# A change to a kernel

A Trainium2 kernel in raw Bass. Each change is traced through the code before it is run; then its result is given, and at the end why.

## The inputs

From the reference program:

~~~python
kernel_name = 'mk_adaln_d1_jaxref_r8_ba6dca'
_drawn_inputs = setup_inputs
def setup_inputs(seed: int=0):
    np.random.seed(seed)
    _w = jnp.asarray
    def _L0_attn_setup():
        import jax, jax.numpy as jnp
        import numpy as np
        DIM = 256
        HIDDEN = 256
        HEADS = 4
        HD = HIDDEN // HEADS
        EPS = 1e-06
        BATCH = 4
        SEQ = 256
        key = jax.random.key(seed)
        k0, k1, k2, k3 = jax.random.split(key, 4)
        s = 0.02
        x = jax.random.normal(k0, (BATCH, SEQ, DIM), dtype=jnp.float32)
        W_in = jax.random.normal(k1, (HIDDEN, DIM), dtype=jnp.float32) * s
        W_gate = jax.random.normal(k2, (4 * HIDDEN, HIDDEN), dtype=jnp.float32) * s
        b_gate = jnp.zeros((4 * HIDDEN,), dtype=jnp.float32)
        rms_w = jnp.ones((HD,), dtype=jnp.float32)
        W_out = jax.random.normal(k3, (DIM, HIDDEN), dtype=jnp.float32) * s
        return {'x': x, 'W_in': W_in, 'W_gate': W_gate, 'b_gate': b_gate, 'rms_w': rms_w, 'W_out': W_out}
    _L0_attn_in = _L0_attn_setup()
    def _L0_ffn_setup():
        import jax, jax.numpy as jnp
        import numpy as np
        H, I, E, TOP_K = (256, 176, 16, 6)
        IS = 352
        NORM_TOPK_PROB = False
        def _silu_and_mul(gate_up):
            d = gate_up.shape[-1] // 2
            g, u = (gate_up[..., :d], gate_up[..., d:])
            return jax.nn.silu(g) * u
        key = jax.random.key(seed)
        ks = jax.random.split(key, 6)
        s = 0.02
        return {'x': jax.random.normal(ks[0], (1, 256, H), jnp.float32), 'gate_w': jax.random.normal(ks[1], (E, H), jnp.float32) * s, 'w1': jax.random.normal(ks[2], (E, 2 * I, H), jnp.float32) * s, 'w2': jax.random.normal(ks[3], (E, H, I), jnp.float32) * s, 'shared_w1': jax.random.normal(ks[4], (2 * IS, H), jnp.float32) * s, 'shared_w2': jax.random.normal(ks[5], (H, IS), jnp.float32) * s}
    _L0_ffn_in = _L0_ffn_setup()
    _L0_c = _w((lambda *s: np.random.randn(*s).astype(np.float32) * 0.05)(4, 256))
    _L0_wmod = _w((lambda *s: np.random.randn(*s).astype(np.float32) * 0.05)(256, 6 * 256) * 256 ** (-0.5))
    _d = {'L0_attn_x': _L0_attn_in['x'], 'L0_attn_W_in': _L0_attn_in['W_in'], 'L0_attn_W_gate': _L0_attn_in['W_gate'], 'L0_attn_b_gate': _L0_attn_in['b_gate'], 'L0_attn_rms_w': _L0_attn_in['rms_w'], 'L0_attn_W_out': _L0_attn_in['W_out'], 'L0_ffn_gate_w': _L0_ffn_in['gate_w'], 'L0_ffn_w1': _L0_ffn_in['w1'], 'L0_ffn_w2': _L0_ffn_in['w2'], 'L0_ffn_shared_w1': _L0_ffn_in['shared_w1'], 'L0_ffn_shared_w2': _L0_ffn_in['shared_w2'], 'L0_c': _L0_c, 'L0_wmod': _L0_wmod}
    _x0 = _d['L0_attn_x']
    _d['L0_attn_x'] = jax.random.normal(jax.random.fold_in(jax.random.key(seed), 1), (4, 512, 256), dtype=_x0.dtype)
    del _x0
    return _d
def setup_inputs(seed=0):
    import zlib
    import numpy as np
    out = dict(_drawn_inputs(seed))
    spreads = {'L0_attn_b_gate': (0.0, 0.321), 'L0_attn_rms_w': (1.0, 0.6)}
    factors = {'L0_attn_W_in': 4.051,
     'L0_attn_W_gate': 3.961,
     'L0_ffn_gate_w': 8.0,
     'L0_ffn_w1': 8.0,
     'L0_ffn_w2': 8.0,
     'L0_ffn_shared_w1': 8.0,
     'L0_ffn_shared_w2': 8.0}
    for name, (base, spread) in spreads.items():
        noise = np.random.default_rng([zlib.crc32(name.encode()), seed]).standard_normal(out[name].shape)
        drawn = base * np.exp(spread * noise) if base else spread * noise
        out[name] = jnp.asarray(drawn.astype(out[name].dtype))
    for name, factor in factors.items():
        out[name] = (out[name] * factor).astype(out[name].dtype)
    return out
~~~

## The kernel

This version passes the check below. Parts that the changes do not touch are left out, as marked.

~~~python
from contextlib import ExitStack
import numpy as np
import concourse.bass as bass
from concourse import mybir
F32 = mybir.dt.float32
F32R = mybir.dt.float32r
I32 = mybir.dt.int32
ALU = mybir.AluOpType
ACT = mybir.ActivationFunctionType
AX = mybir.AxisListType
P = 128
BATCH, SEQ, DIM = 4, 512, 256
HEADS, HEAD_DIM = 4, 64
EXPERTS, EXPERT_HIDDEN, TOP_K = 16, 176, 6
SHARED_HIDDEN = 352
LN_EPS, RMS_EPS, GATE_FLOOR = 1e-5, 1e-6, 0.25
KT = DIM // P
TT = SEQ // P
GATE_C, GATE_I, GATE_F, GATE_O = range(4)
REFERENCE_GATES = (3, 0, 1, 2)
HEADS_PER_TILE = P // HEAD_DIM
SHARED_SLOTS = -(-SHARED_HIDDEN // P)
ROUTED_SLOTS = EXPERTS * EXPERT_HIDDEN // P
SLOTS = SHARED_SLOTS + ROUTED_SLOTS
UP_COLS = KT * 2 * P
SLOT_COLS = UP_COLS + DIM
SHIFT_A, SCALE_A, GAIN_A, SHIFT_B, SCALE_B, GAIN_B = range(6)
MODS = 6
MAX8 = 8
BIG_PROB = 2.0
RSQRT_SEED = float(0x5F3759DF)
DOWN_LAG = 2
ROUTING_RING = 4
DOWN_RING = 4
X_RING = 3
STAGING_SLOT = SLOTS - KT * (MODS + 4) * DIM // SLOT_COLS - 1
class Engine:
    def __init__(self, counts):
        self.steps, self.counts, self.waited = [], counts, {}
    def wait(self, *marks):
        for sem, value in marks:
            if self.waited.get(id(sem), 0) < value:
                self.waited[id(sem)] = value
                self.steps.append(lambda e, s=sem, v=value: e.wait_ge(s, v))
    def do(self, step, sem=None, by=1):
        if sem is None:
            self.steps.append(step)
            return None
        self.counts[id(sem)] = self.counts.get(id(sem), 0) + by
        self.steps.append(lambda e: step(e).then_inc(sem, by))
        return (sem, self.counts[id(sem)])
    def play(self, e):
        for step in self.steps:
            step(e)
def adaln_program(nc, x_in, w_in, w_gate_t, b_gate, rms_w, w_out_t, router_t, shared_w, routed_w,
                  cond_t, w_mod, out):
    ctx = ExitStack()
    with ctx:
        def sb(name, shape, dt=F32):
            return ctx.enter_context(nc.sbuf_tensor(name, shape, dt))
        def sem(name):
            return ctx.enter_context(nc.semaphore(name))
        routing_dram = nc.dram_tensor("routing_dram", [BATCH, EXPERTS, SEQ], F32, kind="Internal").ap()
# ... lines 64 to 77 left out
        mod = sb("mod", [P, MODS, KT, BATCH])
# ... lines 79 to 81 left out
        h_hi = [sb(f"h_hi{i}", [P, KT, SEQ], F32R) for i in range(2)]
        h_lo = [sb(f"h_lo{i}", [P, KT, SEQ], F32R) for i in range(2)]
# ... lines 84 to 88 left out
        h_full = gate_i
# ... lines 90 to 102 left out
        ln_in = sb("ln_in", [P, TT])
        ln_seed = sb("ln_seed", [P, TT], I32)
        ln_y = sb("ln_y", [P, TT], I32)
        ln_t = sb("ln_t", [P, TT])
        NORMS = KT * TT * HEADS_PER_TILE
        rms_in = sb("rms_in", [P, NORMS])
        rms_seed = sb("rms_seed", [P, NORMS], I32)
        rms_y = sb("rms_y", [P, NORMS], I32)
        rms_t = sb("rms_t", [P, NORMS])
# ... lines 112 to 116 left out
        PADDED = EXPERTS + MAX8 - TOP_K
# ... lines 118 to 130 left out
        def bank(name):
            return ctx.enter_context(nc.psum_tensor(name, [P, SEQ], F32))
        pre = [bank(f"pre{i}") for i in range(2)]
# ... lines 134 to 137 left out
        sp, pe, act, dve, pool = (Engine(counts) for _ in range(5))
# ... lines 139 to 141 left out
        W_PARTS = [(0, 1), (1, 3), (3, 7), (7, 12), (12, STAGING_SLOT), (STAGING_SLOT, SLOTS)]
# ... lines 143 to 146 left out
        s_const, s_setup_act, s_setup_dve, s_setup_pe = (sem(n) for n in (
            "s_const", "s_setup_act", "s_setup_dve", "s_setup_pe"))
        s_prep_pe, s_prep_act, s_prep_dve, s_prep_pool = (sem(n) for n in (
            "s_prep_pe", "s_prep_act", "s_prep_dve", "s_prep_pool"))
# ... lines 151 to 153 left out
        s_tanh, s_silu, s_routed, s_act, s_act_hi, s_act_lo = (sem(n) for n in (
            "s_tanh", "s_silu", "s_routed", "s_act", "s_act_hi", "s_act_lo"))
        def split_products(dst, pairs, sem_=None):
            last, n = None, 0
            for (a_hi, a_lo), (b_hi, b_lo) in pairs:
                for a, b in ((a_hi, b_hi), (a_hi, b_lo), (a_lo, b_hi)):
                    n += 1
                    first, end = n == 1, n == 3 * len(pairs)
                    last = pe.do(lambda e, a=a, b=b, f=first, l=end: e.matmul(dst, a, b, start=f, stop=l),
                                 sem_ if end else None)
            return last
        def load(queue, dst, src, sem_):
            return queue.do(lambda e: e.dma_start(dst, src), sem_, 16)
        x_in_rows = x_in.rearrange("b (t p) d -> b p t d", p=P)
# ... lines 168 to 170 left out
        FIRST_MODS = (SCALE_A + 1) * DIM
# ... lines 172 to 182 left out
        def load_slots(i):
            a, b = W_PARTS[i]
            src = shared_w[:, a:b, :] if b <= SHARED_SLOTS else routed_w[:, a - SHARED_SLOTS:b - SHARED_SLOTS, :]
            mark = load(sp, w_slots[:, a:b, :], src, s_w[i])
            for s in range(a, b):
                w_loaded[s] = mark
        for i in range(2):
            load_slots(i)
        x_loaded[1] = load(sp, x_rows[1][:, :, :], x_in_rows[1], s_x[1])
        for i in range(2, len(W_PARTS) - 1):
            load_slots(i)
        x_loaded[2] = load(sp, x_rows[2][:, :, :], x_in_rows[2], s_x[2])
        pool.do(lambda e: e.memset(ident[:, :], 0.0), s_const)
        pool.do(lambda e: e.memset(head_mean[:, :], 0.0), s_const)
        zeroed = pool.do(lambda e: e.memset(probs[:, :, EXPERTS:PADDED], BIG_PROB), s_const)
        pool.wait(zeroed)
        consts_in = pool.do(lambda e: e.affine_select(out=ident[:, :], in_=ident[:, :], compare_op=ALU.not_equal, fill=1.0,
                                          base=0, pattern=[[-1, P]], channel_multiplier=1), s_const)
        for h in range(HEADS_PER_TILE):
            pool.wait(consts_in)
            consts_in = pool.do(lambda e, h=h: e.memset(
                head_mean[h * HEAD_DIM:(h + 1) * HEAD_DIM, h:h + 1], 1.0 / HEAD_DIM), s_const)
        pool.wait(consts_in)
        act.wait(cond_in)
        m = act.do(lambda e: e.activation(cond_tanh[:, :, :], cond[:, :, :], ACT.Tanh, scale=0.5), s_setup_act)
        dve.wait(m)
        silu2 = dve.do(lambda e: e.scalar_tensor_tensor(
            out=cond_silu[:, :, :], in0=cond_tanh[:, :, :], scalar=1.0, in1=cond[:, :, :],
            op0=ALU.add, op1=ALU.mult), s_setup_dve)
        pe.wait(silu2, consts_in)
        mod_ps = sum_ps[0][:, 0:MODS * KT * BATCH]
        def modulation(first, last):
            for n in range(first * KT, last * KT):
                for k in range(KT):
                    m = pe.do(lambda e, n=n, k=k: e.matmul(
                        mod_ps[:, n * BATCH:(n + 1) * BATCH], w_mod_raw[:, k, n * P:(n + 1) * P],
                        cond_silu[:, k, :], start=k == 0, stop=k == KT - 1), s_setup_pe)
            dve.wait(m)
            m = dve.do(lambda e: e.tensor_scalar(
                mod[:, first:last], mod_ps[:, first * KT * BATCH:last * KT * BATCH].rearrange(
                    "p (m k b) -> p m k b", m=last - first, k=KT), 0.5, None, ALU.mult), s_setup_dve)
            dve.wait(m)
            return m
        def one_plus(i):
            m = dve.do(lambda e: e.tensor_scalar(mod[:, i], mod[:, i], 1.0, None, ALU.add), s_setup_dve)
            dve.wait(m)
            return m
        def floored_gain(i):
            m = dve.do(lambda e: e.tensor_scalar(gain_sign[:, :, :], mod[:, i], 0.0, 2.0, ALU.is_ge, ALU.mult),
                       s_setup_dve)
            dve.wait(m)
            m = dve.do(lambda e: e.tensor_scalar(gain_sign[:, :, :], gain_sign[:, :, :], -1.0, None, ALU.add),
                       s_setup_dve)
            dve.wait(m)
            m = dve.do(lambda e: e.tensor_tensor(gain_abs[:, :, :], mod[:, i], gain_sign[:, :, :], ALU.mult),
                       s_setup_dve)
            dve.wait(m)
            m = dve.do(lambda e: e.tensor_scalar(gain_abs[:, :, :], gain_abs[:, :, :], GATE_FLOOR, 0.5,
                                                 ALU.max, ALU.mult), s_setup_dve)
            dve.wait(m)
            m = dve.do(lambda e: e.tensor_tensor(mod[:, i], gain_abs[:, :, :], gain_sign[:, :, :], ALU.mult),
                       s_setup_dve)
            dve.wait(m)
            return m
        pe.wait(first_mods_in)
        modulation(SHIFT_A, SCALE_A + 1)
        first_mods_ready = one_plus(SCALE_A)
        dve.wait(small_in)
        bias_ready = dve.do(lambda e: e.tensor_scalar(half_bias[:, :], gate_bias[:, :], 0.5, None, ALU.mult),
                            s_setup_dve)
        w_gates_ready = {}
        combined_ps = [gate_ps[0], gate_ps[1], up_ps[0], up_ps[1]]
        def combine_weights():
            pe.wait(w_in_in, w_gate_in)
            for n, (half, k) in enumerate((half, k) for half in range(2) for k in range(KT)):
                cols = slice(half * SEQ, (half + 1) * SEQ)
                for kk in range(KT):
                    m = pe.do(lambda e, n=n, k=k, kk=kk, cols=cols: e.matmul(
                        combined_ps[n][:, :], w_in_raw[:, kk, k * P:(k + 1) * P], w_gate_raw[:, kk, cols],
                        start=kk == 0, stop=kk == KT - 1), s_setup_pe)
                act.wait(m)
                hi = act.do(lambda e, n=n, k=k, cols=cols: e.copy(w_gates_hi[:, k, cols], combined_ps[n][:, :]),
                            s_setup_act)
                dve.wait(hi)
                w_gates_ready[half] = dve.do(lambda e, n=n, k=k, cols=cols: e.tensor_tensor(
                    w_gates_lo[:, k, cols], combined_ps[n][:, :], w_gates_hi[:, k, cols].bitcast(F32),
                    ALU.subtract), s_setup_dve)
        def other_setup():
            pe.wait(other_mods_in)
            modulation(GAIN_A, MODS)
            m = one_plus(SCALE_B)
            for i in (GAIN_A, GAIN_B):
                m = floored_gain(i)
            sp.wait(m)
            load_slots(len(W_PARTS) - 1)
            return m
        act.wait(w_out_in)
        hi = act.do(lambda e: e.copy(w_out_hi[:, :, :], w_out_raw), s_setup_act)
        pool.wait(hi)
        w_out_ready = pool.do(lambda e: e.tensor_tensor(
            w_out_lo[:, :, :], w_out_raw, w_out_hi[:, :, :].bitcast(F32), ALU.subtract), s_const)
        pre_free = [[], []]
        def rsqrt(value, seed, y, tmp, sem_):
            yf = y.bitcast(F32)
            m = dve.do(lambda e: e.tensor_scalar(seed, value.bitcast(I32), 1, None, ALU.logical_shift_right), sem_)
            dve.wait(m)
            m = dve.do(lambda e: e.tensor_scalar(y, seed, -1.0, RSQRT_SEED, ALU.mult, ALU.add), sem_)
            for _ in range(3):
                dve.wait(m)
                m = dve.do(lambda e: e.tensor_tensor(tmp, value, yf, ALU.mult), sem_)
                dve.wait(m)
                m = dve.do(lambda e: e.scalar_tensor_tensor(out=tmp, in0=tmp, scalar=-0.5, in1=yf,
                                                            op0=ALU.mult, op1=ALU.mult), sem_)
                dve.wait(m)
                m = dve.do(lambda e: e.scalar_tensor_tensor(out=yf, in0=tmp, scalar=1.5, in1=yf,
                                                            op0=ALU.add, op1=ALU.mult), sem_)
            dve.wait(m)
            return m
        def norm_rows(rows, ready):
            dve.wait(*ready)
            for t in range(TT):
                m = dve.do(lambda e, t=t: e.bn_stats(stats[:, t, :], rows[:, t, :]), s_prep_dve)
            dve.wait(m)
            for t in range(TT):
                m = dve.do(lambda e, t=t: e.bn_aggr(mean_var[:, t, :], stats[:, t, :]), s_prep_dve)
            yield
            dve.wait(m)
            m = dve.do(lambda e: e.tensor_scalar(ln_in[:, :], mean_var[:, :, 1], LN_EPS, None, ALU.add), s_prep_dve)
            dve.wait(m)
            rsqrt(ln_in[:, :], ln_seed[:, :], ln_y[:, :], ln_t[:, :], s_prep_dve)
            inv = ln_y[:, :].bitcast(F32)
            for t in range(TT):
                m = dve.do(lambda e, t=t: e.tensor_scalar(
                    normed[:, t, :], rows[:, t, :], mean_var[:, t, 0:1], inv[:, t:t + 1],
                    ALU.subtract, ALU.mult), s_prep_dve)
            yield
            return m
        def split_rows(hi, lo, full, ready, hi_free):
            act.wait(ready, *hi_free)
            his = [act.do(lambda e, k=k: e.copy(hi[:, k, :], full[:, k, :]), s_prep_act) for k in range(KT)]
            los = []
            for k, (queue, sem_) in enumerate(((dve, s_prep_dve), (pool, s_prep_pool))):
                queue.wait(his[k])
                los.append(queue.do(lambda e, k=k: e.tensor_tensor(
                    lo[:, k, :], full[:, k, :], hi[:, k, :].bitcast(F32), ALU.subtract), sem_))
            return los
        def turn_and_modulate(b, normed_ready, mods_ready, scale, shift, h, h_free):
            pe.wait(normed_ready, consts_in)
            for k in range(KT):
                pe.wait(*pre_free[k])
                for t in range(TT):
                    m = pe.do(lambda e, k=k, t=t: e.transpose(
                        pre[k][:, t * P:(t + 1) * P], normed[:, t, k * P:(k + 1) * P], ident[:, :]),
                        s_prep_pe if t == TT - 1 else None)
                dve.wait(m, mods_ready)
                full = dve.do(lambda e, k=k: e.tensor_scalar(
                    h_full[:, k, :], pre[k][:, :], mod[:, scale, k, b:b + 1], mod[:, shift, k, b:b + 1],
                    ALU.mult, ALU.add), s_prep_dve)
                pre_free[k] = [full]
            yield
            los = split_rows(h_hi[h], h_lo[h], h_full, full, h_free)
            yield
            return full, los
        block_up_done = {}
        finished = {}
        prepared = {}
        h_ready = {}
        routing_ready = {}
        def prepare(b):
            rows, h = x_rows[b % X_RING], b % 2
            h_free = [block_up_done[b - 2]] if b >= 2 else []
            m = yield from norm_rows(rows, [x_loaded[b]])
            if b == 0:
                combine_weights()
            full, los = yield from turn_and_modulate(b, m, first_mods_ready, SCALE_A, SHIFT_A, h, h_free)
            def gate(p, which, k, dst, func, scale, bias):
                n = which * KT + k
                cols = slice(n * P, (n + 1) * P)
                pe.wait(w_gates_ready[which // 2], *pre_free[p])
                mm = split_products(pre[p][:, :], [
                    ((w_gates_hi[:, kk, cols], w_gates_lo[:, kk, cols]),
                     (h_hi[h][:, kk, :], h_lo[h][:, kk, :])) for kk in range(KT)], s_prep_pe)
                act.wait(mm, bias_ready)
                done = act.do(lambda e: e.activation(dst[:, k, :], pre[p][:, :], func, bias=bias[:, n:n + 1],
                                                     scale=scale), s_prep_act)
                pre_free[p] = [done]
                return mm, done
            def input_gates(k):
                _, c = gate(0, GATE_C, k, gate_c, ACT.Tanh, 1.0, gate_bias)
                _, i = gate(1, GATE_I, k, gate_i, ACT.Exp, 1.0, gate_bias)
                return c, i
            def other_gates(k):
                _, f = gate(0, GATE_F, k, gate_f, ACT.Tanh, 0.5, half_bias)
                mm, o = gate(1, GATE_O, k, gate_o, ACT.Tanh, 0.5, half_bias)
                return mm, f, o
            def gated_input(k, c, i):
                pool.wait(c, i)
                return pool.do(lambda e: e.tensor_tensor(gate_i[:, k, :], gate_i[:, k, :], gate_c[:, k, :],
                                                         ALU.mult), s_prep_pool)
            def recurrence(k, f, gated_in):
                dve.wait(f)
                m = dve.do(lambda e: e.tensor_scalar(gate_f[:, k, :], gate_f[:, k, :], 0.5, 0.5,
                                                     ALU.mult, ALU.add), s_prep_dve)
                dve.wait(m, gated_in)
                m = dve.do(lambda e: e.tensor_tensor_scan(
                    cell[:, k, :], gate_f[:, k, :], gate_i[:, k, :], 0.0, ALU.mult, ALU.add), s_prep_dve)
                act.wait(m)
                return act.do(lambda e: e.activation(square[:, k, :], cell[:, k, :], ACT.Square), s_prep_act)
            def mean_squares(k, squared):
                pe.wait(squared)
                if k == 0:
                    pe.wait(*pre_free[0])
                for t in range(TT):
                    at = (k * TT + t) * HEADS_PER_TILE
                    m = pe.do(lambda e, t=t, at=at: e.matmul(
                        pre[0][:, at:at + HEADS_PER_TILE], square[:, k, t * P:(t + 1) * P], head_mean[:, :],
                        start=True, stop=True), s_prep_pe)
                return m
            pe.wait(*los)
            c0, i0 = input_gates(0)
            yield
            gated0 = gated_input(0, c0, i0)
            _, f0, o0 = other_gates(0)
            yield
            squared0 = recurrence(0, f0, gated0)
            c1, i1 = input_gates(1)
            yield
            gated1 = gated_input(1, c1, i1)
            gates_done, f1, o1 = other_gates(1)
            yield
            mean_squares(0, squared0)
            squared1 = recurrence(1, f1, gated1)
            if b == 0:
                prepared["mods"] = other_setup()
            yield
            m = mean_squares(1, squared1)
            dve.wait(m)
            m = dve.do(lambda e: e.tensor_scalar(rms_in[:, :], pre[0][:, 0:NORMS], RMS_EPS, None, ALU.add), s_prep_dve)
            pre_free[0] = [m]
            yield
            dve.wait(m)
            rsqrt(rms_in[:, :], rms_seed[:, :], rms_y[:, :], rms_t[:, :], s_prep_dve)
            inv = rms_y[:, :].bitcast(F32).rearrange("p (n o) -> p n o", o=1)
            wide = inv_rms_wide.rearrange("p k t c -> p (k t c)").rearrange("p (n d) -> p n d", d=HEAD_DIM)
            spread = dve.do(lambda e: e.tensor_copy(wide, inv.broadcast_to([P, NORMS, HEAD_DIM])), s_prep_dve)
            yield
            pe.wait(spread)
            scaled = []
            for k in range(KT):
                pe.wait(*pre_free[k])
                for t in range(TT):
                    m = pe.do(lambda e, k=k, t=t: e.transpose(pre[k][:, t * P:(t + 1) * P],
                                                              inv_rms_wide[:, k, t, :], ident[:, :]), s_prep_pe)
                dve.wait(m)
                m = dve.do(lambda e, k=k: e.tensor_tensor(cell[:, k, :], cell[:, k, :], pre[k][:, :], ALU.mult),
                           s_prep_dve)
                pre_free[k] = [m]
                scaled.append(m)
            yield
            for k, o in enumerate((o0, o1)):
                act.wait(scaled[k])
                m = act.do(lambda e, k=k: e.activation(cell_tanh[:, k, :], cell[:, k, :], ACT.Tanh,
                                                       scale=rms_scale[:, 0:1]), s_prep_act)
                dve.wait(m, o)
                m = dve.do(lambda e, k=k: e.scalar_tensor_tensor(
                    out=cell_out[:, k, :], in0=gate_o[:, k, :], scalar=1.0, in1=cell_tanh[:, k, :],
                    op0=ALU.add, op1=ALU.mult), s_prep_dve)
            yield
            los = split_rows(cell_out_hi, cell_out_lo, cell_out, m, [])
            yield
            pe.wait(w_out_ready, *los)
            for k in range(KT):
                pe.wait(*pre_free[k])
                m = split_products(pre[k][:, :], [
                    ((w_out_hi[:, kk, k * P:(k + 1) * P], w_out_lo[:, kk, k * P:(k + 1) * P]),
                     (cell_out_hi[:, kk, :], cell_out_lo[:, kk, :])) for kk in range(KT)], s_prep_pe)
                act.wait(m, prepared["mods"])
                m = act.do(lambda e, k=k: e.activation(projected[:, k, :], pre[k][:, :], ACT.Copy,
                                                       scale=mod[:, GAIN_A, k, b:b + 1]), s_prep_act)
                pre_free[k] = [m]
            yield
            m = add_turned(rows, projected, m, s_prep_pe, s_prep_dve)
            yield
            m = yield from norm_rows(rows, [m])
            full, los = yield from turn_and_modulate(b, m, prepared["mods"], SCALE_B, SHIFT_B, h, [gates_done])
            h_ready[b] = los
            pe.wait(full, router_in, *pre_free[0])
            for t in range(TT):
                for k in range(KT):
                    m = pe.do(lambda e, t=t, k=k: e.matmul(
                        pre[0][:, t * EXPERTS:(t + 1) * EXPERTS], h_full[:, k, t * P:(t + 1) * P], router_w[:, k, :],
                        start=k == 0, stop=k == KT - 1), s_prep_pe)
            logits = pre[0][:, 0:TT * EXPERTS].rearrange("p (t x) -> p t x", x=EXPERTS)
            by_expert = lambda v: v.rearrange("p (t o) -> p t o", o=1).broadcast_to([P, TT, EXPERTS])
            dve.wait(m)
            m = dve.do(lambda e: e.tensor_reduce(neg_max[:, :], logits, AX.X, ALU.max, negate=True), s_prep_dve)
            dve.wait(m)
            m = dve.do(lambda e: e.tensor_tensor(shifted[:, :, :], logits, by_expert(neg_max[:, :]), ALU.add), s_prep_dve)
            pre_free[0] = [m]
            act.wait(m)
            m = act.do(lambda e: e.activation(exps[:, :, :], shifted[:, :, :], ACT.Exp), s_prep_act)
            yield
            dve.wait(m)
            m = dve.do(lambda e: e.tensor_reduce(exp_sum[:, :], exps[:, :, :], AX.X, ALU.add), s_prep_dve)
            dve.wait(m)
            m = dve.do(lambda e: e.reciprocal(exp_inv[:, :], exp_sum[:, :]), s_prep_dve)
            dve.wait(m)
            m = dve.do(lambda e: e.tensor_tensor(probs[:, :, 0:EXPERTS], exps[:, :, :], by_expert(exp_inv[:, :]),
                                                 ALU.mult), s_prep_dve)
            dve.wait(m, consts_in)
            for t in range(TT):
# ... lines 494 to 505 left out
            for t in range(TT):
                m = pe.do(lambda e, t=t: e.transpose(pre[1][0:EXPERTS, t * P:(t + 1) * P], routing[:, t, :],
                                                     ident[:, :]), s_prep_pe)
            dve.wait(m)
            if b >= 1:
                dve.wait(routing_ready[b - 1])
            m = dve.do(lambda e: e.tensor_copy(routing_t[:, :], pre[1][0:EXPERTS, :]), s_prep_dve)
            pre_free[1] = [m]
            sp.wait(m)
            routing_ready[b] = sp.do(lambda e: e.dma_start(routing_dram[b], routing_t[:, :]), s_routing_dram, 16)
        def add_turned(rows, source, ready, s_pe, s_dve):
            pe.wait(ready)
            for half in range(2):
                pe.wait(*pre_free[half])
                for t in range(TT // 2):
                    for k in range(KT):
                        m = pe.do(lambda e, half=half, t=t, k=k: e.transpose(
                            pre[half][:, t * DIM + k * P:t * DIM + (k + 1) * P],
                            source[:, k, (half * 2 + t) * P:(half * 2 + t + 1) * P], ident[:, :]), s_pe)
                dve.wait(m)
                part = rows[:, half * 2:half * 2 + 2, :].rearrange("p t d -> p (t d)")
                m = dve.do(lambda e, half=half, part=part: e.tensor_tensor(part, part, pre[half][:, :], ALU.add), s_dve)
                pre_free[half] = [m]
            return m
        def finish(b, summed):
            for k in range(KT):
                act.wait(summed, w_out_ready)
                m = act.do(lambda e, k=k: e.activation(mixed[:, k, :], sum_ps[k][:, :], ACT.Copy,
                                                       scale=mod[:, GAIN_B, k, b:b + 1]), s_fin_act)
            sums_read[b] = m
            yield
            m = add_turned(x_rows[b % X_RING], mixed, m, s_fin_pe, s_fin_dve)
            sp.wait(m)
            finished[b] = sp.do(lambda e: e.dma_start(out_rows[b], x_rows[b % X_RING][:, :, :]), s_store[b % X_RING], 16)
            if b + X_RING < BATCH:
                sp.wait(finished[b])
                x_loaded[b + X_RING] = load(sp, x_rows[b % X_RING][:, :, :], x_in_rows[b + X_RING], s_x[b % X_RING])
        sums_read = {}
        TOTAL = BATCH * SLOTS
        up_done, down_done, split_done, act_done, routed, silus, gated = {}, {}, {}, {}, {}, {}, {}
        row_loads = {}
        def split_slot(g):
            s = g % SLOTS
            up_raw, down_raw = w_slots[:, s, 0:UP_COLS], w_slots[:, s, UP_COLS:SLOT_COLS]
            act.wait(w_loaded[s])
            marks = []
            for queue, s_lo, dst_hi, dst_lo, raw, freed in (
                    (pool, s_up_lo, up_hi[g % 2], up_lo[g % 2], up_raw, up_done.get(g - 2)),
                    (dve, s_down_lo, down_hi[g % DOWN_RING], down_lo[g % DOWN_RING], down_raw,
                     down_done.get(g - DOWN_RING))):
                if freed:
                    act.wait(freed)
                hi = act.do(lambda e, d=dst_hi, r=raw: e.copy(d[:, :], r), s_split_hi)
                queue.wait(hi)
                marks.append(queue.do(lambda e, d=dst_lo, h=dst_hi, r=raw: e.tensor_tensor(
                    d[:, :], r, h[:, :].bitcast(F32), ALU.subtract), s_lo))
            split_done[g] = marks
        def load_rows(g):
            b, first = g // SLOTS, (g % SLOTS - SHARED_SLOTS) * P
            ring = routed_index(g) % ROUTING_RING
            sp.wait(routing_ready[b])
            before = [x for x in row_loads if row_loads[x][0] == ring]
            if before:
                sp.wait(routed[max(before)])
            at = 0
            while at < P:
                expert = (first + at) // EXPERT_HIDDEN
                to = min(P, (expert + 1) * EXPERT_HIDDEN - first)
                m = sp.do(lambda e, at=at, to=to, x=expert: e.dma_start(
                    routing_rows[ring][at:to, :], routing_dram[b, x:x + 1, :].broadcast_to([to - at, SEQ])),
                    s_rows[ring], 16)
                at = to
            row_loads[g] = (ring, m)
        def routed_index(g):
            return g // SLOTS * ROUTED_SLOTS + g % SLOTS - SHARED_SLOTS
        def is_shared(g):
            return g % SLOTS < SHARED_SLOTS
        def activate(g):
            buf, ring = hidden[g % 3], g % 2
            dve.wait(silus[g] if is_shared(g) else routed[g], up_done[g])
            m = dve.do(lambda e: e.tensor_tensor(buf[:, :], buf[:, :], up_ps[g % 2][:, :], ALU.mult), s_act)
            gated[g] = m
            act.wait(m)
            if g >= 2:
                act.wait(down_done[g - 2])
            hi = act.do(lambda e: e.copy(act_hi[ring][:, :], buf[:, :]), s_act_hi)
            dve.wait(hi)
            act_done[g] = dve.do(lambda e: e.tensor_tensor(
                act_lo[ring][:, :], buf[:, :], act_hi[ring][:, :].bitcast(F32), ALU.subtract), s_act_lo)
        def down(g):
            b, s = divmod(g, SLOTS)
            pe.wait(act_done[g], *split_done[g])
            if s == 0 and b >= 1:
                pe.wait(sums_read[b - 1])
            for k in range(KT):
                hi, lo = (w[g % DOWN_RING][:, k * P:(k + 1) * P] for w in (down_hi, down_lo))
                for n, (a, v) in enumerate(((hi, act_hi), (hi, act_lo), (lo, act_hi))):
                    m = pe.do(lambda e, k=k, a=a, v=v, n=n: e.matmul(
                        sum_ps[k][:, :], a, v[g % 2][:, :], start=s == 0 and n == 0,
                        stop=s == SLOTS - 1 and n == 2), s_down_mm if (k, n) == (KT - 1, 2) else None)
            down_done[g] = m
        def up(g):
            b = g // SLOTS
            pe.wait(*h_ready[b], *split_done[g])
            for name, ps, part, sem_ in (("gate", gate_ps, 0, s_gate_mm), ("up", up_ps, 1, s_up_mm)):
                if g >= 2:
                    pe.wait(gated[g - 2] if name == "up" else silus[g - 2])
                pairs = []
                for k in range(KT):
                    cols = slice((2 * k + part) * P, (2 * k + part + 1) * P)
                    pairs.append(((up_hi[g % 2][:, cols], up_lo[g % 2][:, cols]),
                                  (h_hi[b % 2][:, k, :], h_lo[b % 2][:, k, :])))
                m = split_products(ps[g % 2][:, :], pairs, sem_)
                if name == "gate":
                    gate_done = m
            up_done[g] = m
            if g % SLOTS == SLOTS - 1:
                block_up_done[b] = m
            return gate_done
        for _ in prepare(0):
            pass
        split_slot(0)
        preparing, finishing = iter(()), iter(())
        for g in range(TOTAL + DOWN_LAG):
            b, s = divmod(g, SLOTS)
            if g + 1 < TOTAL:
                split_slot(g + 1)
            if g < TOTAL:
                if s == 0 and b + 1 < BATCH:
                    preparing = prepare(b + 1)
                gate_done = up(g)
                if not is_shared(g):
                    load_rows(g)
                buf = hidden[g % 3]
                act.wait(gate_done)
                m = act.do(lambda e, g=g, buf=buf: e.activation(buf[:, :], gate_ps[g % 2][:, :], ACT.Tanh,
                                                                scale=0.5), s_tanh)
                dve.wait(m)
                silus[g] = dve.do(lambda e, g=g, buf=buf: e.scalar_tensor_tensor(
                    out=buf[:, :], in0=buf[:, :], scalar=1.0, in1=gate_ps[g % 2][:, :],
                    op0=ALU.add, op1=ALU.mult), s_silu)
                if not is_shared(g):
                    ring, rows_in = row_loads[g]
                    pool.wait(silus[g], rows_in)
                    routed[g] = pool.do(lambda e, buf=buf, ring=ring: e.tensor_tensor(
                        buf[:, :], buf[:, :], routing_rows[ring][:, :], ALU.mult), s_routed)
            if 0 <= g - 1 < TOTAL:
                activate(g - 1)
            if g >= DOWN_LAG:
                down(g - DOWN_LAG)
                if (g - DOWN_LAG) % SLOTS == SLOTS - 1:
                    finishing = finish((g - DOWN_LAG) // SLOTS, down_done[g - DOWN_LAG])
            next(finishing, None)
            next(preparing, None)
        for _ in finishing:
            pass
        for b in range(BATCH):
            sp.wait(finished[b])
        block = ctx.enter_context(nc.Block())
        block.sync(sp.play)
# ... lines 666 to 682 left out
def kernel(**inputs):
# ... lines 684 to 706 left out
    args = [nc.dram_tensor(n, v.shape, mybir.dt.from_np(v.dtype), kind="ExternalInput").ap()
            for n, v in arrays.items()]
    args.append(nc.dram_tensor("out", (BATCH, SEQ, DIM), F32, kind="ExternalOutput").ap())
# ... lines 710 to 712 left out
~~~

## The check

Each version is built for the chip and then run in the instruction-level simulator with its race detector on. The run must end, and the outputs must be finite and agree with the reference within bounds. A version can fail by a data race, a semaphore race, a deadlock, NaN or inf, wrong values, a read of memory that it has not written, or a refusal by the build. The simulator fills memory that was never written with NaN and refuses most reads of bytes that still belong to an earlier tile. The race detector takes semaphore waits and drains, with what follows from them, as order. Queue order serves between TensorE's matmuls and transposes, except in the row-tile case below; on another engine it does not order a compute instruction's write after an earlier compute instruction's read, whatever the distance. It also counts as data races, when nothing orders them, two engines on one PSUM bank and 32-partition quadrant, reads included; two matmuls from different row tiles of one tiling mode into one bank and quadrant; and two Pool instructions in which different Q7 cores both read or both write the same 16 partitions, the cores being counted from each operand's start partition. A wait on an engine's compute instruction covers its earlier compute instructions. Most reads of SBUF or PSUM bytes last written under another tensor's name are refused, padding included.

## Change 1, to the kernel above

~~~diff
--- before.py
+++ after.py
@@ -33,6 +33,7 @@
 ROUTING_RING = 4
 DOWN_RING = 4
 X_RING = 3
+PREPARE_AHEAD = 3
 STAGING_SLOT = SLOTS - KT * (MODS + 4) * DIM // SLOT_COLS - 1
 class Engine:
     def __init__(self, counts):
@@ -269,64 +270,68 @@
                     ALU.subtract), s_setup_dve)
         def other_setup():
             pe.wait(other_mods_in)
-            modulation(GAIN_A, MODS)
-            m = one_plus(SCALE_B)
-            for i in (GAIN_A, GAIN_B):
-                m = floored_gain(i)
-            sp.wait(m)
+            modulation(GAIN_A, GAIN_A + 1)
+            prepared[GAIN_A] = floored_gain(GAIN_A)
+            yield
+            modulation(SHIFT_B, SCALE_B + 1)
+            prepared[SCALE_B] = one_plus(SCALE_B)
+            yield
+            modulation(GAIN_B, MODS)
+            prepared[GAIN_B] = floored_gain(GAIN_B)
+            sp.wait(prepared[GAIN_B])
             load_slots(len(W_PARTS) - 1)
-            return m
+        prepared = {}
         act.wait(w_out_in)
         hi = act.do(lambda e: e.copy(w_out_hi[:, :, :], w_out_raw), s_setup_act)
         pool.wait(hi)
         w_out_ready = pool.do(lambda e: e.tensor_tensor(
             w_out_lo[:, :, :], w_out_raw, w_out_hi[:, :, :].bitcast(F32), ALU.subtract), s_const)
         pre_free = [[], []]
-        def rsqrt(value, seed, y, tmp, sem_):
+        def rsqrt(value, seed, y, tmp):
             yf = y.bitcast(F32)
-            m = dve.do(lambda e: e.tensor_scalar(seed, value.bitcast(I32), 1, None, ALU.logical_shift_right), sem_)
-            dve.wait(m)
-            m = dve.do(lambda e: e.tensor_scalar(y, seed, -1.0, RSQRT_SEED, ALU.mult, ALU.add), sem_)
+            m = dve.do(lambda e: e.tensor_scalar(seed, value.bitcast(I32), 1, None, ALU.logical_shift_right),
+                       s_prep_dve)
+            dve.wait(m)
+            m = dve.do(lambda e: e.tensor_scalar(y, seed, -1.0, RSQRT_SEED, ALU.mult, ALU.add), s_prep_dve)
             for _ in range(3):
-                dve.wait(m)
-                m = dve.do(lambda e: e.tensor_tensor(tmp, value, yf, ALU.mult), sem_)
-                dve.wait(m)
-                m = dve.do(lambda e: e.scalar_tensor_tensor(out=tmp, in0=tmp, scalar=-0.5, in1=yf,
-                                                            op0=ALU.mult, op1=ALU.mult), sem_)
-                dve.wait(m)
-                m = dve.do(lambda e: e.scalar_tensor_tensor(out=yf, in0=tmp, scalar=1.5, in1=yf,
-                                                            op0=ALU.add, op1=ALU.mult), sem_)
-            dve.wait(m)
+                for step in (lambda e: e.tensor_tensor(tmp, value, yf, ALU.mult),
+                             lambda e: e.tensor_tensor(tmp, tmp, yf, ALU.mult),
+                             lambda e: e.tensor_scalar(tmp, tmp, -0.5, 1.5, ALU.mult, ALU.add),
+                             lambda e: e.tensor_tensor(yf, yf, tmp, ALU.mult)):
+                    pool.wait(m)
+                    m = pool.do(step, s_prep_pool)
             return m
         def norm_rows(rows, ready):
             dve.wait(*ready)
             for t in range(TT):
                 m = dve.do(lambda e, t=t: e.bn_stats(stats[:, t, :], rows[:, t, :]), s_prep_dve)
             dve.wait(m)
+            yield
+            dve.wait(m)
             for t in range(TT):
                 m = dve.do(lambda e, t=t: e.bn_aggr(mean_var[:, t, :], stats[:, t, :]), s_prep_dve)
-            yield
             dve.wait(m)
             m = dve.do(lambda e: e.tensor_scalar(ln_in[:, :], mean_var[:, :, 1], LN_EPS, None, ALU.add), s_prep_dve)
             dve.wait(m)
-            rsqrt(ln_in[:, :], ln_seed[:, :], ln_y[:, :], ln_t[:, :], s_prep_dve)
+            m = rsqrt(ln_in[:, :], ln_seed[:, :], ln_y[:, :], ln_t[:, :])
+            yield
+            dve.wait(m)
             inv = ln_y[:, :].bitcast(F32)
             for t in range(TT):
                 m = dve.do(lambda e, t=t: e.tensor_scalar(
                     normed[:, t, :], rows[:, t, :], mean_var[:, t, 0:1], inv[:, t:t + 1],
                     ALU.subtract, ALU.mult), s_prep_dve)
-            yield
             return m
         def split_rows(hi, lo, full, ready, hi_free):
-            act.wait(ready, *hi_free)
-            his = [act.do(lambda e, k=k: e.copy(hi[:, k, :], full[:, k, :]), s_prep_act) for k in range(KT)]
+            dve.wait(ready, *hi_free)
+            his = [dve.do(lambda e, k=k: e.tensor_copy(hi[:, k, :], full[:, k, :]), s_prep_dve) for k in range(KT)]
             los = []
             for k, (queue, sem_) in enumerate(((dve, s_prep_dve), (pool, s_prep_pool))):
                 queue.wait(his[k])
                 los.append(queue.do(lambda e, k=k: e.tensor_tensor(
                     lo[:, k, :], full[:, k, :], hi[:, k, :].bitcast(F32), ALU.subtract), sem_))
             return los
-        def turn_and_modulate(b, normed_ready, mods_ready, scale, shift, h, h_free):
+        def turn_and_modulate(b, normed_ready, mods_ready, scale, shift, h, h_users):
             pe.wait(normed_ready, consts_in)
             for k in range(KT):
                 pe.wait(*pre_free[k])
@@ -334,27 +339,25 @@
                     m = pe.do(lambda e, k=k, t=t: e.transpose(
                         pre[k][:, t * P:(t + 1) * P], normed[:, t, k * P:(k + 1) * P], ident[:, :]),
                         s_prep_pe if t == TT - 1 else None)
-                dve.wait(m, mods_ready)
-                full = dve.do(lambda e, k=k: e.tensor_scalar(
-                    h_full[:, k, :], pre[k][:, :], mod[:, scale, k, b:b + 1], mod[:, shift, k, b:b + 1],
-                    ALU.mult, ALU.add), s_prep_dve)
+                act.wait(m, mods_ready)
+                full = act.do(lambda e, k=k: e.activation(
+                    h_full[:, k, :], pre[k][:, :], ACT.Identity, bias=mod[:, shift, k, b:b + 1],
+                    scale=mod[:, scale, k, b:b + 1]), s_prep_act)
                 pre_free[k] = [full]
             yield
-            los = split_rows(h_hi[h], h_lo[h], h_full, full, h_free)
-            yield
+            los = split_rows(h_hi[h], h_lo[h], h_full, full, h_users())
             return full, los
         block_up_done = {}
         finished = {}
-        prepared = {}
         h_ready = {}
         routing_ready = {}
         def prepare(b):
             rows, h = x_rows[b % X_RING], b % 2
-            h_free = [block_up_done[b - 2]] if b >= 2 else []
+            h_users = lambda: [block_up_done[b - 2]] if b >= 2 else []
             m = yield from norm_rows(rows, [x_loaded[b]])
             if b == 0:
                 combine_weights()
-            full, los = yield from turn_and_modulate(b, m, first_mods_ready, SCALE_A, SHIFT_A, h, h_free)
+            full, los = yield from turn_and_modulate(b, m, first_mods_ready, SCALE_A, SHIFT_A, h, h_users)
             def gate(p, which, k, dst, func, scale, bias):
                 n = which * KT + k
                 cols = slice(n * P, (n + 1) * P)
@@ -413,15 +416,19 @@
             mean_squares(0, squared0)
             squared1 = recurrence(1, f1, gated1)
             if b == 0:
-                prepared["mods"] = other_setup()
+                other = other_setup()
+                next(other)
             yield
             m = mean_squares(1, squared1)
             dve.wait(m)
             m = dve.do(lambda e: e.tensor_scalar(rms_in[:, :], pre[0][:, 0:NORMS], RMS_EPS, None, ALU.add), s_prep_dve)
             pre_free[0] = [m]
-            yield
-            dve.wait(m)
-            rsqrt(rms_in[:, :], rms_seed[:, :], rms_y[:, :], rms_t[:, :], s_prep_dve)
+            if b == 0:
+                next(other)
+            dve.wait(m)
+            m = rsqrt(rms_in[:, :], rms_seed[:, :], rms_y[:, :], rms_t[:, :])
+            yield
+            dve.wait(m)
             inv = rms_y[:, :].bitcast(F32).rearrange("p (n o) -> p n o", o=1)
             wide = inv_rms_wide.rearrange("p k t c -> p (k t c)").rearrange("p (n d) -> p n d", d=HEAD_DIM)
             spread = dve.do(lambda e: e.tensor_copy(wide, inv.broadcast_to([P, NORMS, HEAD_DIM])), s_prep_dve)
@@ -438,6 +445,8 @@
                            s_prep_dve)
                 pre_free[k] = [m]
                 scaled.append(m)
+            if b == 0:
+                next(other, None)
             yield
             for k, o in enumerate((o0, o1)):
                 act.wait(scaled[k])
@@ -456,16 +465,16 @@
                 m = split_products(pre[k][:, :], [
                     ((w_out_hi[:, kk, k * P:(k + 1) * P], w_out_lo[:, kk, k * P:(k + 1) * P]),
                      (cell_out_hi[:, kk, :], cell_out_lo[:, kk, :])) for kk in range(KT)], s_prep_pe)
-                act.wait(m, prepared["mods"])
+                act.wait(m, prepared[GAIN_A])
                 m = act.do(lambda e, k=k: e.activation(projected[:, k, :], pre[k][:, :], ACT.Copy,
                                                        scale=mod[:, GAIN_A, k, b:b + 1]), s_prep_act)
                 pre_free[k] = [m]
             yield
             m = add_turned(rows, projected, m, s_prep_pe, s_prep_dve)
-            yield
             m = yield from norm_rows(rows, [m])
-            full, los = yield from turn_and_modulate(b, m, prepared["mods"], SCALE_B, SHIFT_B, h, [gates_done])
+            full, los = yield from turn_and_modulate(b, m, prepared[SCALE_B], SCALE_B, SHIFT_B, h, lambda: [gates_done])
             h_ready[b] = los
+            yield
             pe.wait(full, router_in, *pre_free[0])
             for t in range(TT):
                 for k in range(KT):
@@ -529,7 +538,7 @@
             return m
         def finish(b, summed):
             for k in range(KT):
-                act.wait(summed, w_out_ready)
+                act.wait(summed, w_out_ready, prepared[GAIN_B])
                 m = act.do(lambda e, k=k: e.activation(mixed[:, k, :], sum_ps[k][:, :], ACT.Copy,
                                                        scale=mod[:, GAIN_B, k, b:b + 1]), s_fin_act)
             sums_read[b] = m
@@ -622,8 +631,7 @@
             if g % SLOTS == SLOTS - 1:
                 block_up_done[b] = m
             return gate_done
-        for _ in prepare(0):
-            pass
+        print("stages", 1 + sum(1 for _ in prepare(0)))
         split_slot(0)
         preparing, finishing = iter(()), iter(())
         for g in range(TOTAL + DOWN_LAG):
@@ -631,8 +639,10 @@
             if g + 1 < TOTAL:
                 split_slot(g + 1)
             if g < TOTAL:
-                if s == 0 and b + 1 < BATCH:
-                    preparing = prepare(b + 1)
+                upcoming, start = divmod(g + PREPARE_AHEAD, SLOTS)
+                if (start == 0 or g == 0) and upcoming + 1 < BATCH:
+                    assert next(preparing, None) is None
+                    preparing = prepare(upcoming + 1)
                 gate_done = up(g)
                 if not is_shared(g):
                     load_rows(g)
~~~

### Trace

1. The diff, in order.
   - `PREPARE_AHEAD = 3`: a new constant, used at the end.
   - `other_setup` becomes a generator with three `modulation` calls over `mod_ps`, which is `sum_ps[0][:, 0:48]`. Marks go to `prepared[GAIN_A]`, `prepared[SCALE_B]` and `prepared[GAIN_B]`.
   - `rsqrt`: the Newton steps move to Pool (`s_prep_pool`) on `ln_*` and `rms_*`.
   - `norm_rows`: yields move.
   - `split_rows`: hi copies move from ScalarE to VectorE.
   - `turn_and_modulate`: `h_full` is written by a ScalarE Identity from `pre[k]`; `h_users` is called late.
   - `prepare`: three `next(other)` calls, new marks, a yield after `h_ready[b]`.
   - `finish`: waits also on `prepared[GAIN_B]`.
   - Main loop: a stage count is printed, and `prepare` starts three slots early.

2. Newton arithmetic. Steps: tmp = value·y, tmp = tmp·y, tmp = 1.5 − 0.5·tmp, y = y·tmp. This is the same iteration as before, up to rounding. All operands are SBUF, so Pool may take them. Every step has `pool.wait(m)`, the first on VectorE's seed mark, and both callers do `dve.wait(m)` before reading `inv`. The Trainium skill's GPSIMD page warns that consecutive Pool instructions are no barrier between cores; the waits close that.

3. hi on VectorE. `dve.wait(ready, *hi_free)`, then his[0] and his[1], then `queue.wait(his[k])` before each lo. PE waits `*los`: VectorE's lo[0] follows his[1] in the queue, so both hi halves are covered, and Pool's lo[1] has its own mark. F32R outputs were already written by VectorE for lo. The `cell_out` call passes `[]`, which unpacks.

4. `h_full` on ScalarE. Bias and scale are `[P,1]` slices of `mod`, legal for ACTIVATE, and `act.wait(m, mods_ready)` covers both inputs. `h_full` is `gate_i`. Does the write in `prepare(2)` overtake Pool's lo[1] read of `h_full` from `prepare(1)`? PE does not wait on those `los` until `up(25)`, while the transposes of `prepare(2)` are queued at g=24. However, `rsqrt` in `prepare(2)` runs on Pool after that read, VectorE waits on it, `normed` follows, PE waits `normed_ready`, and ScalarE waits PE. That chain orders the write.

5. Early start. SLOTS = 3 + 22 = 25. At g=0, `upcoming, start` = 0, 3 and `g == 0` starts `prepare(1)`. At g=22, divmod(25, 25) = (1, 0) starts `prepare(2)`; at g=47, `prepare(3)`; at g=72, upcoming+1 = 4 and nothing starts. For `prepare(2)`, stage calls fall at g=22 (stats), 23 (rsqrt), 24 (transposes, Identity) and 25 (split). `h_users()` is evaluated at g=25, after `up(24)` has set `block_up_done[0]`, so no KeyError. `x_loaded[3]` is set by `finish(0)` around g=27, before g=47.

6. Stage count. Printed yields in `prepare`: 2 + 1 in the first norm and turn, 4 through the gates, then one each after squared1, rsqrt, spread, scaled, cell_out, split and projected, then 2 + 1, one after `h_ready`, one after `exps`: 19, so 20 stages. Lines 494 to 505 are left out and may hold more. `prepare(1)` gets 22 calls at g=0..21 plus the one inside the assert. That assert compares with None, which a bare yield returns too, so it never fires. Nothing printed breaks here.

7. The split modulation. Is each PE write into `sum_ps[0]` ordered after VectorE's previous read of that bank? The calls, in queue order for b=0:
   - `recurrence(1, f1, gated1)`: VectorE scan, then ScalarE `Square`, giving `squared1`.
   - first `next(other)`: `pe.wait(other_mods_in)`, matmuls into `mod_ps` columns 16..23 (n = 4, 5; KT·BATCH = 8 per mod), `dve.wait(m)`, then VectorE `tensor_scalar` reads `mod_ps` (call it D1), then the five steps of `floored_gain`.
   - `mean_squares(1, squared1)`: `pe.wait(squared)`, four matmuls into `pre[0]`.
   - VectorE writes `rms_in`.
   - second `next(other)`: `modulation(SHIFT_B, SCALE_B + 1)` queues matmuls into columns 24..39 of the same bank. `modulation` contains no `pe.wait`.

8. What could put D1 before those second matmuls? The only PE wait between is `squared1`. That mark comes from ScalarE after the scan, and the scan precedes D1 in VectorE's queue; a wait on it covers VectorE's work up to the scan only. `mean_squares(1, …)` has k=1, so the `pre_free[0]` wait is skipped. VectorE's `dve.wait(m)` before `rms_in` orders VectorE after PE, the other direction. `prepare(0)` is drained alone by `sum(1 for _ in prepare(0))`, so no main-loop waits interleave. No chain exists from D1 to the second group.

9. Do different columns excuse it? The Trainium skill's PSUM page says a TensorE write and a VectorE read on the same bank and quadrant collide even at disjoint columns. Both accesses span all four quadrants of `sum_ps[0]`. The check counts this as a data race whether or not the timing overlaps.

10. Neighbours of that fault. Before the third group, PE does `pe.wait(spread)`, a VectorE mark issued after the second read of `mod_ps`, so that one is ordered. The first group follows the earliest SHIFT_A/SCALE_A read through `w_gates_ready`, a later VectorE mark. `down(0)` waits `act_done[0]`, a VectorE mark later than all of them. Only the second group is exposed. The old code had a single `modulation(GAIN_A, MODS)` there, with no such pair.

11. Weighing. The Pool, ScalarE and early-start moves close on printed lines. The unordered pair, D1 against the SHIFT_B/SCALE_B matmuls in bank `sum_ps[0]`, is present on every schedule and is met in setup, before any block runs. Values would probably still be right, since the columns differ. The forecast is a data race reported as a PSUM bank conflict between TensorE and VectorE.

Verdict before the run: it fails with a data race (chance of passing: 4 in 100).

### Result

The version failed with a data race.

~~~text
PsumBankConflict: PSUM bank conflict (core 0): PE WRITE(sum_ps0) and the earlier DVE READ(sum_ps0) both use PSUM bank 6, partitions 0-31, and nothing orders them: the earlier instruction is DVE instruction #31 and engine PE is only synchronized with DVE instructions through #30.
Prior Instruction I-4279 : DVE TensorScalarPtr wait:S[s_setup_pe]>=20 out=[dt.float32@mod_set+16:[[48, 128], [1, 8]]] in=[dt.float32@sum_ps0_set+16:[[512, 128], [1, 8]], 0.5] op0=AluOpType.mult reverse0=False op1=AluOpType.bypass reverse1=False apply_transpose=False is_tensor_scalar_addr=False is_scalar_tensor_tensor=False is_tensor_tensor_scan=False negate_second_output=False  update:S[s_setup_dve]++1
Current Instruction I-430 :  PE Matmult out=[dt.float32@sum_ps0_set+24:[[512, 128], [1, 4]]] in=[dt.float32@cond_silu_set:[[8, 128], [1, 4]], dt.float32@w_slots_set+14592:[[19200, 128], [1, 128]]] start_tensor_calc=True stop_tensor_calc=False tile_size=(128, 128) tile_position=(0, 0)  update:S[s_setup_pe]++1
  Fi
~~~

## Trying a fix

Steps 7 and 8 found this: DVE instruction #31 reads `sum_ps0` columns 16 to 23, and the PE write at column 24 (bank 6) is ordered only through #30. PE needs a mark at or after that read; `prepared[GAIN_A]` is one. The message is cut after "Fi".

~~~diff
--- before.py
+++ after.py
@@ -274,4 +274,5 @@
             prepared[GAIN_A] = floored_gain(GAIN_A)
             yield
+            pe.wait(prepared[GAIN_A])
             modulation(SHIFT_B, SCALE_B + 1)
             prepared[SCALE_B] = one_plus(SCALE_B)
~~~

The mark of `floored_gain(GAIN_A)` follows the read of `mod_ps` on VectorE, so the second matmul group now follows that read. VectorE needs only the first group to reach the mark, so no cycle arises. The third group already follows `pe.wait(spread)`. What remains is a fault hidden behind this one, for instance buffers shared in left-out lines that meet differently under the earlier start of `prepare`. A pass is likely. Chance of passing: 80 in 100.

The patched version passed the check.

The pass confirms that PE's wait orders the second matmul group after the read, and that the check finds no second fault behind it; the patched version was not run on a chip. The patch cures the fault. It gives up the overlap of that group with the five steps of `floored_gain(GAIN_A)`, which do not touch `mod_ps`. `modulation` itself could instead keep the read's mark and wait for it.

## Why change 1 failed

The deciding rule is that two engines may not touch one PSUM bank and quadrant unordered, disjoint columns included. The check states it, and the Trainium skill's PSUM page gives it for the chip: the collision raises an error and a colliding read mostly returns wrong data. A chip is therefore exposed too; whether the two overlap in time there is not run.

Before the change a single call, `modulation(GAIN_A, MODS)`, filled all the remaining columns and one read followed.

The trace in hindsight. Steps 7 and 8 decided it: the bank, the columns and the missing PE wait hold in the code and agree with the message.

Step 11 gives a wrong reason in "Values would probably still be right, since the columns differ": on a chip accesses to different columns of one bank and quadrant still collide when they overlap in time, and a colliding read mostly gets wrong data.

The pass of the patched version, which keeps the Pool Newton steps, the ScalarE Identity and the early `prepare` with the stages as the change left them, settles in the simulator the doubts of steps 2 to 6, left-out lines included. Step 10's claim that the first and third groups are ordered holds in the code, and the patched version adds no wait for them.

To carry over. When one batch of matmuls into a shared PSUM bank is split into several with a VectorE or ScalarE access after each, check for each later batch that PE's waits, directly or through another engine, put it after the previous access wherever the two share a 32-partition quadrant, even where the columns differ.
